# Node-update pass of the first layer: the vector-product sum split between VectorE and TensorE, and the first two `z1` matmuls of a block issued one block earlier

A Trainium2 kernel in raw Bass, reviewed for correctness before it was run.

## The reference

~~~python
import numpy as np
import jax
import jax.numpy as jnp
def _softmax(x, axis=-1):
    return jax.nn.softmax(x, axis=axis)
def _gelu(x):
    return jax.nn.gelu(x, approximate=True)
def _silu(x):
    return jax.nn.silu(x)
def _sigmoid(x):
    return jax.nn.sigmoid(x)
def _layernorm(x, axis=-1, eps=1e-05):
    m = jnp.mean(x, axis=axis, keepdims=True)
    v = jnp.var(x, axis=axis, keepdims=True)
    return (x - m) / jnp.sqrt(v + eps)
def _scatter_add(tgt, idx, src, axis=0):
    return tgt.at[idx].add(src)
def _segment_sum(src, seg, n):
    return jax.ops.segment_sum(src, seg, n)
kernel_name = 'mk_gnn_preln_d2_gnn_r8_570a43'
def setup_inputs(seed: int=0):
    np.random.seed(seed)
    _w = jnp.asarray
    def _rec_inputs():
        import jax
        import jax.numpy as jnp
        _gk = jax.random.key(seed)
        x = -1.686e-05 + 1 * jax.random.normal(jax.random.fold_in(_gk, 1), (6250, 160), jnp.float32)
        src = jax.random.randint(jax.random.fold_in(_gk, 2), (100000,), 0, 6250, jnp.int32)
        dst = jax.random.randint(jax.random.fold_in(_gk, 3), (100000,), 0, 6250, jnp.int32)
        _o = jnp.argsort(dst, stable=True)
        src = src[_o]
        dst = dst[_o]
        edge_attr_16 = 6.40344e-05 + 1.00026 * jax.random.normal(jax.random.fold_in(_gk, 11), (100000, 16), jnp.float32)
        edge_attr_4 = 0.0007022 + 0.999661 * jax.random.normal(jax.random.fold_in(_gk, 12), (100000, 4), jnp.float32)
        node_vec1 = -0.00915711 + 0.999674 * jax.random.normal(jax.random.fold_in(_gk, 14), (6250, 1), jnp.float32)
        return (x, src, dst, edge_attr_16, edge_attr_4, node_vec1)
    x, src, dst, edge_attr_16, edge_attr_4, node_vec1 = _rec_inputs()
    def _L0_gnn_setup():
        import jax, jax.numpy as jnp
        import numpy as np
        MUL0, MUL1 = (64, 32)
        INV_SQRT3 = 1.0 / np.sqrt(3.0)
        def _split(x):
            return (x[:, :MUL0], x[:, MUL0:].reshape(x.shape[0], MUL1, 3))
        def _merge(o0, o1):
            return jnp.concatenate([o0, o1.reshape(o1.shape[0], -1)], axis=-1)
        def _tp(x0, x1, y0, y1, w000, w011, w101, w110):
            fan0 = x0.shape[1] * y0.shape[1] + x1.shape[1] * y1.shape[1]
            fan1 = x0.shape[1] * y1.shape[1] + x1.shape[1] * y0.shape[1]
            out0 = (jnp.einsum('eu,ev,uvw->ew', x0, y0, w000) + INV_SQRT3 * jnp.einsum('euk,evk,uvw->ew', x1, y1, w110)) / np.sqrt(fan0)
            out1 = (jnp.einsum('eu,evk,uvw->ewk', x0, y1, w011) + jnp.einsum('euk,ev,uvw->ewk', x1, y0, w101)) / np.sqrt(fan1)
            return (out0, out1)
        def _lin(x0, x1, w0, w1):
            return (x0 @ w0 / np.sqrt(x0.shape[1]), jnp.einsum('euk,uv->evk', x1, w1) / np.sqrt(x1.shape[1]))
        key = jax.random.key(seed)
        ks = jax.random.split(key, 20)
        N, E = (6250, 62500)
        inp = {'node_features': jax.random.normal(ks[0], (N, MUL0 + 3 * MUL1), dtype=jnp.float32), 'edge_index': jax.random.randint(ks[1], (2, E), 0, N, dtype=jnp.int64), 'edge_attr_tensor': jax.random.normal(ks[2], (E, 4), dtype=jnp.float32), 'node_attr_scalar_raw': jax.random.normal(ks[3], (N, 1), dtype=jnp.float32), 'wm000': jax.random.normal(ks[4], (MUL0, 1, MUL0), dtype=jnp.float32), 'wm011': jax.random.normal(ks[5], (MUL0, 1, MUL1), dtype=jnp.float32), 'wm101': jax.random.normal(ks[6], (MUL1, 1, MUL1), dtype=jnp.float32), 'wm110': jax.random.normal(ks[7], (MUL1, 1, MUL0), dtype=jnp.float32), 'lm0': jax.random.normal(ks[8], (MUL0, MUL0), dtype=jnp.float32), 'lm1': jax.random.normal(ks[9], (MUL1, MUL1), dtype=jnp.float32), 'wu000': jax.random.normal(ks[10], (MUL0, MUL0, MUL0), dtype=jnp.float32), 'wu011': jax.random.normal(ks[11], (MUL0, MUL1, MUL1), dtype=jnp.float32), 'wu101': jax.random.normal(ks[12], (MUL1, MUL0, MUL1), dtype=jnp.float32), 'wu110': jax.random.normal(ks[13], (MUL1, MUL1, MUL0), dtype=jnp.float32), 'lu0': jax.random.normal(ks[14], (MUL0, MUL0), dtype=jnp.float32), 'lu1': jax.random.normal(ks[15], (MUL1, MUL1), dtype=jnp.float32)}
        return inp
    _L0_gnn_all = _L0_gnn_setup()
    _L0_gnn_in = {k: v for k, v in _L0_gnn_all.items() if k in ('wm000', 'wm011', 'wm101', 'wm110', 'lm0', 'lm1', 'wu000', 'wu011', 'wu101', 'wu110', 'lu0', 'lu1')}
    del _L0_gnn_all
    def _L1_gnn_setup():
        import jax, jax.numpy as jnp
        import numpy as np
        N_NODES = 12500
        N_EDGES = 100000
        MUL_S = 64
        MUL_V = 32
        DIM = MUL_S + 3 * MUL_V
        EDGE_SCALAR_DIM = 16
        ISQ3 = 1.0 / np.sqrt(3.0)
        ISQ2 = 1.0 / np.sqrt(2.0)
        def _forward(x, edge_index, edge_feat, edge_scalars, W_ss, W_sv, W_vs, W_vv, W_rad, b_rad, L_s, L_v):
            src, dst = (edge_index[0], edge_index[1])
            n = x.shape[0]
            xs = x[:, :MUL_S]
            xv = x[:, MUL_S:].reshape(n, MUL_V, 3)
            xs_e = xs[src]
            xv_e = xv[src]
            es = edge_feat[:, 0]
            ev = edge_feat[:, 1:4]
            out_s = (jnp.einsum('eu,uo->eo', xs_e * es[:, None], W_ss) / np.sqrt(MUL_S) + jnp.einsum('eud,ed,uo->eo', xv_e, ev, W_vv) * ISQ3 / np.sqrt(MUL_V)) * ISQ2
            out_v = (jnp.einsum('eu,ed,uv->evd', xs_e, ev, W_sv) * ISQ3 / np.sqrt(MUL_S) + jnp.einsum('eud,e,uv->evd', xv_e, es, W_vs) * ISQ3 / np.sqrt(MUL_V)) * ISQ2
            messages = jnp.concatenate([out_s, out_v.reshape(-1, 3 * MUL_V)], axis=1)
            scale = jax.nn.sigmoid(edge_scalars @ W_rad.T + b_rad)
            messages = messages * scale
            agg = jax.ops.segment_sum(messages, dst, num_segments=n)
            h = x + agg
            hs = h[:, :MUL_S]
            hv = h[:, MUL_S:].reshape(n, MUL_V, 3)
            ys = hs @ L_s / np.sqrt(MUL_S)
            yv = jnp.einsum('nud,uv->nvd', hv, L_v) / np.sqrt(MUL_V)
            return jnp.concatenate([ys, yv.reshape(n, 3 * MUL_V)], axis=1)
        key = jax.random.key(seed)
        ks = jax.random.split(key, 12)
        x = jax.random.normal(ks[0], (N_NODES, DIM), dtype=jnp.float32)
        edge_index = jax.random.randint(ks[1], (2, N_EDGES), 0, N_NODES, dtype=jnp.int64)
        edge_feat = jax.random.normal(ks[2], (N_EDGES, 4), dtype=jnp.float32)
        edge_scalars = jax.random.normal(ks[3], (N_EDGES, EDGE_SCALAR_DIM), dtype=jnp.float32)
        W_ss = jax.random.normal(ks[4], (MUL_S, MUL_S), dtype=jnp.float32)
        W_sv = jax.random.normal(ks[5], (MUL_S, MUL_V), dtype=jnp.float32)
        W_vs = jax.random.normal(ks[6], (MUL_V, MUL_V), dtype=jnp.float32)
        W_vv = jax.random.normal(ks[7], (MUL_V, MUL_S), dtype=jnp.float32)
        W_rad = jax.random.normal(ks[8], (DIM, EDGE_SCALAR_DIM), dtype=jnp.float32) / np.sqrt(EDGE_SCALAR_DIM)
        b_rad = jax.random.normal(ks[9], (DIM,), dtype=jnp.float32) * 0.1
        L_s = jax.random.normal(ks[10], (MUL_S, MUL_S), dtype=jnp.float32)
        L_v = jax.random.normal(ks[11], (MUL_V, MUL_V), dtype=jnp.float32)
        return {'x': x, 'edge_index': edge_index, 'edge_feat': edge_feat, 'edge_scalars': edge_scalars, 'W_ss': W_ss, 'W_sv': W_sv, 'W_vs': W_vs, 'W_vv': W_vv, 'W_rad': W_rad, 'b_rad': b_rad, 'L_s': L_s, 'L_v': L_v}
    _L1_gnn_all = _L1_gnn_setup()
    _L1_gnn_in = {k: v for k, v in _L1_gnn_all.items() if k in ('W_ss', 'W_sv', 'W_vs', 'W_vv', 'W_rad', 'b_rad', 'L_s', 'L_v')}
    del _L1_gnn_all
    return {'x': x, 'src': src, 'dst': dst, 'edge_attr_16': edge_attr_16, 'edge_attr_4': edge_attr_4, 'node_vec1': node_vec1, 'L0_gnn_wm000': _L0_gnn_in['wm000'], 'L0_gnn_wm011': _L0_gnn_in['wm011'], 'L0_gnn_wm101': _L0_gnn_in['wm101'], 'L0_gnn_wm110': _L0_gnn_in['wm110'], 'L0_gnn_lm0': _L0_gnn_in['lm0'], 'L0_gnn_lm1': _L0_gnn_in['lm1'], 'L0_gnn_wu000': _L0_gnn_in['wu000'], 'L0_gnn_wu011': _L0_gnn_in['wu011'], 'L0_gnn_wu101': _L0_gnn_in['wu101'], 'L0_gnn_wu110': _L0_gnn_in['wu110'], 'L0_gnn_lu0': _L0_gnn_in['lu0'], 'L0_gnn_lu1': _L0_gnn_in['lu1'], 'L1_gnn_W_ss': _L1_gnn_in['W_ss'], 'L1_gnn_W_sv': _L1_gnn_in['W_sv'], 'L1_gnn_W_vs': _L1_gnn_in['W_vs'], 'L1_gnn_W_vv': _L1_gnn_in['W_vv'], 'L1_gnn_W_rad': _L1_gnn_in['W_rad'], 'L1_gnn_b_rad': _L1_gnn_in['b_rad'], 'L1_gnn_L_s': _L1_gnn_in['L_s'], 'L1_gnn_L_v': _L1_gnn_in['L_v']}
def reference(x, src, dst, edge_attr_16, edge_attr_4, node_vec1, L0_gnn_wm000, L0_gnn_wm011, L0_gnn_wm101, L0_gnn_wm110, L0_gnn_lm0, L0_gnn_lm1, L0_gnn_wu000, L0_gnn_wu011, L0_gnn_wu101, L0_gnn_wu110, L0_gnn_lu0, L0_gnn_lu1, L1_gnn_W_ss, L1_gnn_W_sv, L1_gnn_W_vs, L1_gnn_W_vv, L1_gnn_W_rad, L1_gnn_b_rad, L1_gnn_L_s, L1_gnn_L_v):
    import jax
    import jax.numpy as jnp
    def _L0_gnn_ref(node_features, edge_index, edge_attr_tensor, node_attr_scalar_raw, wm000, wm011, wm101, wm110, lm0, lm1, wu000, wu011, wu101, wu110, lu0, lu1):
        import jax, jax.numpy as jnp
        import numpy as np
        MUL0, MUL1 = (64, 32)
        INV_SQRT3 = 1.0 / np.sqrt(3.0)
        def _split(x):
            return (x[:, :MUL0], x[:, MUL0:].reshape(x.shape[0], MUL1, 3))
        def _merge(o0, o1):
            return jnp.concatenate([o0, o1.reshape(o1.shape[0], -1)], axis=-1)
        def _tp(x0, x1, y0, y1, w000, w011, w101, w110):
            fan0 = x0.shape[1] * y0.shape[1] + x1.shape[1] * y1.shape[1]
            fan1 = x0.shape[1] * y1.shape[1] + x1.shape[1] * y0.shape[1]
            out0 = (jnp.einsum('eu,ev,uvw->ew', x0, y0, w000) + INV_SQRT3 * jnp.einsum('euk,evk,uvw->ew', x1, y1, w110)) / np.sqrt(fan0)
            out1 = (jnp.einsum('eu,evk,uvw->ewk', x0, y1, w011) + jnp.einsum('euk,ev,uvw->ewk', x1, y0, w101)) / np.sqrt(fan1)
            return (out0, out1)
        def _lin(x0, x1, w0, w1):
            return (x0 @ w0 / np.sqrt(x0.shape[1]), jnp.einsum('euk,uv->evk', x1, w1) / np.sqrt(x1.shape[1]))
        N = node_features.shape[0]
        row, col = (edge_index[0], edge_index[1])
        r_vec = edge_attr_tensor[:, :3]
        dist = edge_attr_tensor[:, 3:4]
        e0 = dist
        e1 = r_vec[:, None, :]
        xj0, xj1 = _split(node_features[col])
        m0, m1 = _tp(xj0, xj1, e0, e1, wm000, wm011, wm101, wm110)
        d0, d1 = _lin(xj0, xj1, lm0, lm1)
        msgs = _merge(m0 + d0, m1 + d1)
        agg = jax.ops.segment_sum(msgs, row, num_segments=N)
        a0, a1 = _split(agg)
        x0, x1 = _split(node_features)
        u0, u1 = _tp(x0, x1, a0, a1, wu000, wu011, wu101, wu110)
        ud0, ud1 = _lin(x0, x1, lu0, lu1)
        return node_features + _merge(u0 + ud0, u1 + ud1)
    def _L1_gnn_ref(x, edge_index, edge_feat, edge_scalars, W_ss, W_sv, W_vs, W_vv, W_rad, b_rad, L_s, L_v):
        import jax, jax.numpy as jnp
        import numpy as np
        N_NODES = 12500
        N_EDGES = 100000
        MUL_S = 64
        MUL_V = 32
        DIM = MUL_S + 3 * MUL_V
        EDGE_SCALAR_DIM = 16
        ISQ3 = 1.0 / np.sqrt(3.0)
        ISQ2 = 1.0 / np.sqrt(2.0)
        def _forward(x, edge_index, edge_feat, edge_scalars, W_ss, W_sv, W_vs, W_vv, W_rad, b_rad, L_s, L_v):
            src, dst = (edge_index[0], edge_index[1])
            n = x.shape[0]
            xs = x[:, :MUL_S]
            xv = x[:, MUL_S:].reshape(n, MUL_V, 3)
            xs_e = xs[src]
            xv_e = xv[src]
            es = edge_feat[:, 0]
            ev = edge_feat[:, 1:4]
            out_s = (jnp.einsum('eu,uo->eo', xs_e * es[:, None], W_ss) / np.sqrt(MUL_S) + jnp.einsum('eud,ed,uo->eo', xv_e, ev, W_vv) * ISQ3 / np.sqrt(MUL_V)) * ISQ2
            out_v = (jnp.einsum('eu,ed,uv->evd', xs_e, ev, W_sv) * ISQ3 / np.sqrt(MUL_S) + jnp.einsum('eud,e,uv->evd', xv_e, es, W_vs) * ISQ3 / np.sqrt(MUL_V)) * ISQ2
            messages = jnp.concatenate([out_s, out_v.reshape(-1, 3 * MUL_V)], axis=1)
            scale = jax.nn.sigmoid(edge_scalars @ W_rad.T + b_rad)
            messages = messages * scale
            agg = jax.ops.segment_sum(messages, dst, num_segments=n)
            h = x + agg
            hs = h[:, :MUL_S]
            hv = h[:, MUL_S:].reshape(n, MUL_V, 3)
            ys = hs @ L_s / np.sqrt(MUL_S)
            yv = jnp.einsum('nud,uv->nvd', hv, L_v) / np.sqrt(MUL_V)
            return jnp.concatenate([ys, yv.reshape(n, 3 * MUL_V)], axis=1)
        return _forward(x, edge_index, edge_feat, edge_scalars, W_ss, W_sv, W_vs, W_vv, W_rad, b_rad, L_s, L_v)
    edge_index = jnp.stack([src, dst])
    h = jnp.maximum(_layernorm(x, axis=-1), 0.0)
    x = x + _L0_gnn_ref(h, edge_index, edge_attr_4, node_vec1, L0_gnn_wm000, L0_gnn_wm011, L0_gnn_wm101, L0_gnn_wm110, L0_gnn_lm0, L0_gnn_lm1, L0_gnn_wu000, L0_gnn_wu011, L0_gnn_wu101, L0_gnn_wu110, L0_gnn_lu0, L0_gnn_lu1)
    h = jnp.maximum(_layernorm(x, axis=-1), 0.0)
    x = x + _L1_gnn_ref(h, edge_index, edge_attr_4, edge_attr_16, L1_gnn_W_ss, L1_gnn_W_sv, L1_gnn_W_vs, L1_gnn_W_vv, L1_gnn_W_rad, L1_gnn_b_rad, L1_gnn_L_s, L1_gnn_L_v)
    return x
_drawn_inputs = setup_inputs
def setup_inputs(seed=0):
    import zlib
    import numpy as np
    out = dict(_drawn_inputs(seed))
    spreads = {}
    factors = {'L1_gnn_b_rad': 6.324}
    for name, (base, spread) in spreads.items():
        noise = np.random.default_rng([zlib.crc32(name.encode()), seed]).standard_normal(out[name].shape)
        drawn = base * np.exp(spread * noise) if base else spread * noise
        out[name] = jnp.asarray(drawn.astype(out[name].dtype))
    for name, factor in factors.items():
        out[name] = (out[name] * factor).astype(out[name].dtype)
    return out
~~~

## The kernel before

This version passed the check below.

Parts that the change does not touch are left out, as marked.

~~~python
from contextlib import ExitStack
import concourse.bass as bass
from concourse import mybir
import numpy as np
P = 128
N, E = 6250, 100000
F, S, V = 160, 64, 32
NB = -(-N // P)
NBE = NB + NB % 2
NN = NB * P
EC = -(-E // P)
EN = EC * P
SW = 2 * P
SLOTS, RSLOTS = 4, 8
W = (EN + NB * (SW - 1)) // SW
W = -(-W // RSLOTS) * RSLOTS
TURNS = W // RSLOTS
Q = -(-W // P)
R0, R1 = 8, 32
CH = 17
PIECES = EC // CH
assert PIECES * CH == EC and PIECES % 2 == 0
A0 = F + F + 3 * S + 3 * V
HALF = A0 // 2
TM = V + 3 * V
TW = TM + F
KC = -(-A0 // P)
WB = 0
WT = KC * F
WU = WT + 2 * TM
WF = WU + F
WG = WF + 2 * F
WZ = WG + F
W110 = WZ + S
WS = W110 + 8 * S
C_ID, C_TRI, C_ONE, C_IOTA, C_WIN = 0, P, 2 * P, 3 * P, 4 * P
CW = 4 * P + Q
EPS = 1e-5
def program(nc, xin, rec0, rec1, key0, key1, wsmall, wscale, wbig, const, out):
    f32, i32 = mybir.dt.float32, mybir.dt.int32
    ALU, ACT, AX = mybir.AluOpType, mybir.ActivationFunctionType, mybir.AxisListType
    ds = bass.ds
    ctx = ExitStack()
    with ctx:
        ctx.enter_context(nc.allow_non_contiguous_dma(reason="short tables"))
        def sb(name, shape, dt=f32):
            return ctx.enter_context(nc.sbuf_tensor(name, shape, dt))
        def sem(name):
            return ctx.enter_context(nc.semaphore(name))
        hD = nc.dram_tensor("h_rows", [NN, F], f32).ap()
        tD = nc.dram_tensor("t_rows", [NN, TW], f32).ap()
        x2D = nc.dram_tensor("x2_rows", [NN, F], f32).ap()
        posD = [nc.dram_tensor(f"pos{l}", [P, EC], i32).ap() for l in range(2)]
        eD = [nc.dram_tensor(f"sorted{l}", [EN + SW, r], i32).ap() for l, r in ((0, R0), (1, R1))]
        tabD = [nc.dram_tensor(f"windows{l}", [2, Q * P], i32).ap() for l in range(2)]
        baseD = [nc.dram_tensor(f"bases{l}", [1, Q * P], f32).ap() for l in range(2)]
# ... lines 57 to 59 left out
        RW = 9600
# ... lines 61 to 70 left out
        ps = ctx.enter_context(nc.psum_tensor("ps", [P, 8, 512], f32))
# ... lines 72 to 88 left out
        in_key = [sem(f"in_key{l}") for l in range(2)]
        in_x, in_c, in_ws = sem("in_x"), sem("in_c"), sem("in_ws")
        cnt_ready, off_ready = sem("cnt_ready"), sem("off_ready")
        pos_ready, pos_stored = sem("pos_ready"), sem("pos_stored")
        tabs_ready, tabs_stored = sem("tabs_ready"), sem("tabs_stored")
        tail_ready, tail_stored = sem("tail_ready"), sem("tail_stored")
        var_ready, std_ready = sem("var_ready"), sem("std_ready")
        h_ready, h_stored = sem("h_ready"), sem("h_stored")
        acc_clear = sem("acc_clear")
        dv = sem("dv")
        dv_cnt = [sem(f"dv_cnt{l}") for l in range(2)]
        dv_rank = [sem(f"dv_rank{l}") for l in range(2)]
        dv_bn = sem("dv_bn")
        piece = [[sem(f"piece{l}{h}") for h in range(2)] for l in range(2)]
        sent = [[sem(f"sent{l}{h}") for h in range(2)] for l in range(2)]
        tab_in = sem("tab_in")
        pool_go = sem("pool_go")
        rec_in = [[sem(f"rec_in{l}{s}") for s in range(RSLOTS)] for l in range(2)]
        row_in = [[sem(f"row_in{l}{s}") for s in range(SLOTS)] for l in range(2)]
        key_done = [sem(f"key_done{l}") for l in range(2)]
        scaled = [sem(f"scaled{l}") for l in range(2)]
        built = [sem(f"built{l}") for l in range(2)]
        summed = [sem(f"summed{l}") for l in range(2)]
        added = [sem(f"added{l}") for l in range(2)]
        attr_t, attr_c, gate_mm, gate_done = sem("attr_t"), sem("attr_c"), sem("gate_mm"), sem("gate_done")
        z_in, z_sum, v_add, z_t, z_t_sb, z_mm = sem("z_in"), sem("z_sum"), sem("v_add"), sem("z_t"), sem("z_t_sb"), sem("z_mm")
        msg = sem("msg")
        wbig_in, u_x_in = sem("wbig_in"), sem("u_x_in")
        agg_c, agg_t, agg_t_sb, agg_mm, agg_sb = sem("agg_c"), sem("agg_t"), sem("agg_t_sb"), sem("agg_mm"), sem("agg_sb")
        h_t, h_t_sb, z1_mm, z1_used = sem("h_t"), sem("h_t_sb"), sem("z1_mm"), sem("z1_used")
        u_norm, u_fin = sem("u_norm"), sem("u_fin")
        w000_scaled = sem("w000_scaled")
        z0_prod, z0_t, z0_t_sb, z0_mm = sem("z0_prod"), sem("z0_t"), sem("z0_t_sb"), sem("z0_mm")
        g_done, g_t, g_t_sb = sem("g_done"), sem("g_t"), sem("g_t_sb")
        y_done, u_var, u_std, h2_done = sem("y_done"), sem("u_var"), sem("u_std"), sem("h2_done")
        h2_kept, h2_t, h2_t_sb, t_mm, t_sb = sem("h2_kept"), sem("h2_t"), sem("h2_t_sb"), sem("t_mm"), sem("t_sb")
        u_dve = sem("u_dve")
        u_t_out, u_x2_out = sem("u_t_out"), sem("u_x2_out")
        f_x_in, f_pe, f_act, f_dve, f_out = sem("f_x_in"), sem("f_pe"), sem("f_act"), sem("f_dve"), sem("f_out")
        xu = room[:, 0:SLOTS * 2 * A0].rearrange("p (s c f) -> p s c f", s=SLOTS, c=2)
        oh = room[:, SLOTS * 2 * A0:SLOTS * 2 * (A0 + P)].rearrange("p (s c f) -> p s c f", s=SLOTS, c=2)
        at[0] = 0
        def part(words):
            at[0] += words
            assert at[0] <= RW
            return room[:, at[0] - words:at[0]]
        tb = part(SLOTS * 2 * TW).rearrange("p (s c f) -> p s c f", s=SLOTS, c=2)
        oh1 = part(4 * 2 * P).rearrange("p (s c f) -> p s c f", s=4, c=2)
        sc = part(2 * 2 * 192).rearrange("p (s c f) -> p s c f", s=2, c=2)
        mg = part(4 * 2 * F).rearrange("p (s c f) -> p s c f", s=4, c=2)
        gt = part(4 * 2 * F).rearrange("p (s c f) -> p s c f", s=4, c=2)
        zq, vq = (part(2 * 3 * V).rearrange("p (c v d) -> p c v d", c=2, d=3) for _ in range(2))
        atr = part(2 * P).rearrange("p (s f) -> p s f", s=2)
        zT = part(2 * 2 * P).rearrange("p (s f) -> p s f", s=2)
        at[0] = 0
        w000 = part(S * S // 2)
        w1x1 = part(V * V)
        mb = part(3 * 512)
        pz = part(3 * 512)
        gT = part(1024)
        aT = part(KC * P)
        ab = aT[:, 0:A0]
        cat = part(P)
        aS = [part(F) for _ in range(2)]
        catT = [part(P) for _ in range(2)]
        x1T = [part(P) for _ in range(2)]
        xb, y = part(F), part(F)
# ... lines 156 to 176 left out
        def pairs(eng, node):
            node(0, 0, first=True)
            node(1, 1)
            with loop(eng, 1, (NB - 1) // 2) as i:
# ... lines 181 to 185 left out
        def send(sp, l):
# ... lines 187 to 195 left out
            for h in range(2):
                one(0, h, True)
            with loop(sp, 1, PIECES // 2) as j:
                for h in range(2):
                    one(j, h, False)
        def load_tables(sp, l):
            sp.wait_ge(tabs_stored, 48 * (l + 1))
# ... lines 203 to 220 left out
        def nodes_io(sp):
# ... lines 222 to 224 left out
            def one(b, first):
# ... lines 226 to 231 left out
                sp.dma_start(x2D[ds(b * P, P), :], y).then_inc(u_x2_out, 16)
            one(0, True)
            with loop(sp, 1, NB) as b:
                one(b, False)
            rows(NB - 1)
        @block.sync
# ... lines 238 to 339 left out
        def _(dve):
# ... lines 341 to 355 left out
            def ranks(l):
# ... lines 357 to 378 left out
                with loop(dve, 0, NBE // 2) as j:
                    for h in range(2):
# ... lines 381 to 383 left out
                        v.tensor_tensor_scan(run[h], ones[:, 0:1].to_broadcast((P, EC)), eq[h], off[:, ds(b, 1)],
                                             ALU.mult, ALU.add).then_inc(dv_rank[l], 1)
                        dve.wait_ge(dv_rank[l], n + 1)
                        v.tensor_scalar(eq[1 - h], blkf, iota[:, ds(b + 1, 1)], None, ALU.is_equal).then_inc(dv_rank[l], 1)
# ... lines 388 to 396 left out
                for q in range(Q):
                    i = cst[:, C_WIN + q:C_WIN + q + 1]
                    c.link(v.tensor_scalar(mask[:, 0:NB], wend[:, 0:NB], i, None, ALU.is_le))
                    c.link(v.tensor_reduce(wb_[:, q:q + 1], mask[:, 0:NB], AX.X, ALU.add))
                    c.link(v.tensor_tensor(mask[:, 0:NB], mask[:, 0:NB], pad[:, 0:NB], ALU.mult))
                    c.link(v.tensor_reduce(wpad[:, q:q + 1], mask[:, 0:NB], AX.X, ALU.add))
                c.link(v.scalar_tensor_tensor(wst, cst[:, C_WIN:C_WIN + Q], float(SW), wpad, ALU.mult, ALU.subtract))
                c.link(v.tensor_scalar(wst, wst, float(EN), None, ALU.min))
                c.link(v.tensor_scalar(wb_, wb_, float(NB - 1), None, ALU.min))
                c.link(v.tensor_scalar(wbase, wb_, -float(P), None, ALU.mult))
                c.link(v.tensor_copy(wsti, wst))
                c.link(v.tensor_copy(wbi, wb_))
# ... lines 409 to 411 left out
            dve.wait_ge(in_ws, 32)
            c.link(v.tensor_tensor(ws[:, :], ws[:, :], scl, ALU.mult))
            dve.wait_ge(in_x, 16)
            with loop(dve, 0, NB) as b:
# ... lines 416 to 419 left out
            c.link(v.tensor_tensor(mean, me, mo, ALU.add))
            c.link(v.tensor_scalar(mean, mean, 0.5, None, ALU.mult))
            c.link(v.tensor_tensor(tmpn, me, mean, ALU.subtract))
            c.link(v.tensor_tensor(tmpn, tmpn, tmpn, ALU.mult))
            c.link(v.tensor_tensor(var, ve, vo, ALU.add))
            c.link(v.tensor_scalar(var, var, 1.0 / F, EPS, ALU.mult, ALU.add))
            v.tensor_tensor(var, var, tmpn, ALU.add).then_inc(var_ready, 1)
            dve.wait_ge(std_ready, 1)
# ... lines 428 to 430 left out
            c.link(v.tensor_tensor(hS[:, :, :], xs, over(mean), ALU.subtract))
            c.link(v.tensor_tensor(hS[:, :, :], hS[:, :, :], over(rstd), ALU.mult))
            v.tensor_scalar(hS[:, :, :], hS[:, :, :], 0.0, None, ALU.max).then_inc(h_ready, 1)
            ranks(1)
# ... lines 435 to 445 left out
            def products(it, s):
# ... lines 447 to 452 left out
                v.tensor_tensor(x0r, xu[:, s4, :, 0:S].rearrange("p c (o u) -> p c o u", o=1).to_broadcast((P, 2, 3, S)),
                                rr.rearrange("p c (k o) -> p c k o", o=1).to_broadcast((P, 2, 3, S)), ALU.mult).then_inc(built[0], 1)
                x1r = xu[:, s4, :, 2 * F + 3 * S:A0].rearrange("p c (u k) -> p c u k", k=3)
                v.tensor_tensor(x1r, xu[:, s4, :, S:F].rearrange("p c (u k) -> p c u k", k=3),
                                rr.rearrange("p c (o k) -> p c o k", o=1).to_broadcast((P, 2, V, 3)), ALU.mult).then_inc(built[0], 1)
            def add(l, w, s):
                blk = dve.value_load(tab[0:1, ds(w + W, 1)], min_val=0, max_val=NB - 1)
# ... lines 460 to 467 left out
            def edges0(it, s):
                products(it, s)
                if not (isinstance(it, int) and it == 0 and s == 0):
                    add(0, it * RSLOTS + s - 1, s - 1)
            window_turns(dve, edges0)
            add(0, W - 1, W - 1)
            dve.wait_ge(added[0], W)
            dve.wait_ge(wbig_in, 16)
            v.tensor_scalar(w000, w000, 5120.0 ** -0.5, None, ALU.mult).then_inc(w000_scaled, 1)
            U_DVE, U_FIN = 5, 7
            def finish(b, k, first=False):
                po = ps[:, 7, 0:F]
                if k == 0:
                    dve.wait_ge(u_x_in, (b + 1) * 16)
                    v.tensor_tensor(xb, xb, hS[:, ds(b, 1), :].rearrange("p b f -> p (b f)"), ALU.add).then_inc(u_fin, 1)
                elif k == 1:
                    dve.wait_ge(z0_mm, b * 8 + 8)
# ... lines 485 to 488 left out
                    v.scalar_tensor_tensor(y[:, S:F].rearrange("p (w k) -> p k w", k=3),
                                           o1s.rearrange("p (k w) -> p k w", k=3), 1.0 / 64,
                                           po[:, S:F].rearrange("p (w k) -> p k w", k=3), ALU.mult, ALU.add).then_inc(u_fin, 1)
                    dve.wait_ge(u_fin, b * U_FIN + 1)
                    v.tensor_tensor(y[:, 0:S], po[:, 0:S], xb[:, 0:S], ALU.add).then_inc(u_fin, 1)
                elif k == 2:
                    dve.wait_ge(u_fin, b * U_FIN + 3)
                    v.tensor_tensor(y[:, S:F], y[:, S:F], xb[:, S:F], ALU.add).then_inc(y_done, 1)
                elif k == 3:
                    dve.wait_ge(y_done, b + 1)
                    v.memset(jk, 0.0).then_inc(u_fin, 1)
                    v.bn_stats(st6, y).then_inc(u_fin, 1)
                elif k == 4:
                    dve.wait_ge(u_fin, b * U_FIN + 5)
                    v.memset(jk, 0.0).then_inc(u_fin, 1)
                    v.bn_aggr(mv[:, 0:2], st6).then_inc(u_fin, 1)
                elif k == 5:
                    dve.wait_ge(u_fin, b * U_FIN + 7)
                    v.tensor_scalar(mv[:, 2:3], mv[:, 1:2], EPS, None, ALU.add).then_inc(u_var, 1)
            def normalised(b, k):
                if k == 0:
                    dve.wait_ge(u_std, b + 1)
                    v.reciprocal(mv[:, 3:4], mv[:, 2:3]).then_inc(u_norm, 1)
                elif k == 1:
                    dve.wait_ge(u_norm, b * 2 + 1)
                    v.tensor_scalar(hb, y, mv[:, 0:1], mv[:, 3:4], ALU.subtract, ALU.mult).then_inc(u_norm, 1)
                else:
                    dve.wait_ge(u_norm, b * 2 + 2)
                    v.tensor_scalar(hb, hb, 0.0, None, ALU.max).then_inc(h2_done, 1)
            def node(b, p, first=False):
                n = Steps(u_dve, b * U_DVE)
                def after(step):
                    dve.wait_ge(u_dve, n.start + step)
                x1 = hS[:, ds(b, 1), S:F].rearrange("p b (u k) -> p (b u) k", k=3)
                a1 = aS[p][:, S:F].rearrange("p (u k) -> p u k", k=3)
                def z0_product(j):
                    if j < 3:
                        dve.wait_ge(g_t, b * 2 + 2)
                    else:
                        dve.wait_ge(z0_t, b * 8 + j - 2)
                    v.tensor_tensor(pz[:, 512 * (j % 3):512 * (j % 3) + 512].rearrange("p (u v) -> p u v", v=S),
                                    hS[:, ds(b, 1), 8 * j:8 * j + 8].rearrange("p b (u o) -> p (b u) o", o=1).to_broadcast((P, 8, S)),
                                    aS[p][:, 0:S].rearrange("p (o v) -> p o v", o=1).to_broadcast((P, 8, S)),
                                    ALU.mult).then_inc(z0_prod, 1)
                def g_product(half):
                    if half:
                        dve.wait_ge(g_t, b * 2 + 1)
                    elif not first:
                        dve.wait_ge(z0_t, b * 8)
                    v.tensor_tensor(pz.rearrange("p (k u v) -> p k u v", k=3, v=V),
                                    x1[:, 16 * half:16 * half + 16, :].rearrange("p (u o) k -> p k u o", o=1).to_broadcast((P, 3, 16, V)),
                                    a1.rearrange("p (o v) k -> p k o v", o=1).to_broadcast((P, 3, 16, V)),
                                    ALU.mult).then_inc(g_done, 1)
                def out1(u):
                    dve.wait_ge(z1_mm, b * 4 + u + 1)
                    if u:
                        after(u)
                    lo = 16 * (u // 2)
                    cf = (a1, x1)[u % 2][:, lo:lo + 16, :].rearrange("p (u o) k -> p k u o", o=1)
                    v.tensor_tensor(mb.rearrange("p (k j w) -> p k j w", k=3, w=V),
                                    ps[:, u % 2, :].rearrange("p (o j w) -> p o j w", o=1, w=V).to_broadcast((P, 3, 16, V)),
                                    cf.to_broadcast((P, 3, 16, V)), ALU.mult).then_inc(z1_used, 1)
                def out1_sum(u):
                    dve.wait_ge(z1_used, b * 4 + u + 1)
                    n.inc(v.tensor_reduce(o1[:, u * 3 * V:(u + 1) * 3 * V].rearrange("p (k w) -> p k w", k=3),
                                          mb.rearrange("p (k j w) -> p k w j", k=3, w=V), AX.X, ALU.add))
                def behind(part, k):
                    if not first:
                        part(b - 1, k)
                dve.wait_ge(agg_sb, b + 1)
                g_product(0)
                behind(finish, 0)
                out1(0)
                if not first:
                    finish(b - 1, 1, isinstance(b, int) and b == 1)
                out1_sum(0)
                behind(finish, 2)
                g_product(1)
                behind(finish, 3)
                out1(1)
                behind(finish, 4)
                out1_sum(1)
                behind(finish, 5)
                z0_product(0)
                z0_product(1)
                behind(normalised, 0)
                out1(2)
                behind(normalised, 1)
                z0_product(2)
                behind(normalised, 2)
                z0_product(3)
                out1_sum(2)
                z0_product(4)
                z0_product(5)
                out1(3)
                z0_product(6)
                z0_product(7)
                out1_sum(3)
                if not first:
                    dve.wait_ge(y_done, b)
                after(4)
                n.inc(v.tensor_reduce(o1s, o1.rearrange("p (u c) -> p c u", u=4), AX.X, ALU.add))
                assert n.n == U_DVE, n.n
            pairs(dve, node)
            for k in range(6):
                finish(NB - 1, k)
            for k in range(3):
                normalised(NB - 1, k)
            dve.wait_ge(tab_in, 96)
            dve.wait_ge(h2_kept, NB)
            c.link(v.memset(acc1, 0.0))
            def factors(it, s):
# ... lines 601 to 604 left out
                at_least(dve, z_sum, w)
                v.tensor_tensor(zq, tb[:, s4, :, TM + S:TW].rearrange("p c (v d) -> p c v d", d=3), ev, ALU.mult).then_inc(z_in, 1)
                at_least(dve, v_add, w)
                v.tensor_tensor(vq, tb[:, s4, :, 0:V].rearrange("p c (v o) -> p c v o", o=1).to_broadcast((P, 2, V, 3)),
                                ev, ALU.mult).then_inc(z_in, 1)
                dve.wait_ge(z_in, w * 2 + 1)
                at_least(dve, z_t, w - 1)
# ... lines 612 to 619 left out
            def gated(w, s):
# ... lines 621 to 623 left out
                v.tensor_tensor(mg[:, s4, :, 0:S], ps[:, 6 + t2, 0:2 * S].rearrange("p (c u) -> p c u", c=2),
                                gt[:, s4, :, 0:S], ALU.mult).then_inc(msg, 1)
                dve.wait_ge(v_add, w + 1)
                v.tensor_tensor(mg[:, s4, :, S:F], mg[:, s4, :, S:F], gt[:, s4, :, S:F], ALU.mult).then_inc(msg, 1)
            def edges1(it, s):
                w = it * RSLOTS + s
                start = isinstance(it, int) and it == 0
                factors(it, s)
                if not (start and s < 1):
                    gated(w - 1, s - 1)
                if not (start and s < 2):
                    add(1, w - 2, s - 2)
            window_turns(dve, edges1)
# ... lines 637 to 640 left out
            def last(b, first):
# ... lines 642 to 651 left out
                n.inc(v.tensor_tensor(fo, ps[:, 7, 0:F], fx, ALU.add))
            last(0, True)
            with loop(dve, 1, NB) as b:
                last(b, False)
        @block.scalar
        def _(act):
# ... lines 658 to 672 left out
            window_turns(act, dist)
            def copy_sums(b, first=False):
                h = hS[:, ds(b, 1), :].rearrange("p b f -> p (b f)")
                if not first:
# ... lines 677 to 683 left out
                a.activation(aT[0:A0 - 4 * P, 4 * P:5 * P], ps[0:A0 - 4 * P, 6, 0:P], ACT.Copy).then_inc(agg_t_sb, 1)
            def copy_aggregates(b, p, first=False):
                act.wait_ge(agg_mm, b + 1)
                a.activation(cat[:, 0:S], ps[:, 5, 0:S], ACT.Copy)
                if not first:
                    act.wait_ge(z1_used, b * 4 - 4)
                    act.wait_ge(z0_mm, b * 8 - 8)
                a.activation(aS[p], ps[:, 5, 0:F], ACT.Copy).then_inc(agg_sb, 1)
            def copy_factors(b, p):
                act.wait_ge(h_t, b + 1)
                a.activation(catT[p], ps[:, 6, 0:P], ACT.Copy)
                a.activation(x1T[p][0:3 * V, :], ps[0:3 * V, 6, P:2 * P], ACT.Copy).then_inc(h_t_sb, 1)
            def std(b):
                act.wait_ge(u_var, b + 1)
                a.activation(mv[:, 2:3], mv[:, 2:3], ACT.Sqrt).then_inc(u_std, 1)
            def copy_h2(b):
# ... lines 700 to 702 left out
                a.activation(hS[:, ds(b, 1), :].rearrange("p b f -> p (b f)"), hb, ACT.Copy).then_inc(h2_kept, 1)
            def copy_rows(b, first=False):
                act.wait_ge(t_mm, b + 1)
                if not first:
                    act.wait_ge(u_t_out, b * 16)
                a.activation(tS[:, TM:TW], hb, ACT.Copy)
                a.activation(tS[:, 0:TM], ps[:, 6, 0:TM], ACT.Copy).then_inc(t_sb, 1)
            def node(b, p, first=False):
                last = isinstance(b, int) and b == NB - 1
                def g_copy(half):
                    act.wait_ge(g_t, b * 2 + half + 1)
                    if not first:
                        act.wait_ge(z0_mm, b * 8)
                    a.activation(gT[:, half * 512:half * 512 + 512], ps[:, 4, :], ACT.Copy).then_inc(g_t_sb, 1)
                def z0_copy(j):
                    act.wait_ge(z0_t, b * 8 + j + 1)
                    if not (first and j < 2):
                        act.wait_ge(z0_mm, b * 8 + j - 1)
                    a.activation(cT[j % 2], ps[:, 2 + j % 2, :], ACT.Copy).then_inc(z0_t_sb, 1)
# ... lines 722 to 733 left out
                for j in range(8):
                    z0_copy(j)
                    if j == 3 and not first:
                        copy_h2(b - 1)
                    if j == 5 and not first:
                        copy_rows(b - 1, isinstance(b, int) and b == 1)
            act.wait_ge(added[0], W)
            copy_sums(0, True)
            copy_aggregates(0, 0, True)
            copy_factors(0, 0)
            pairs(act, node)
# ... lines 745 to 757 left out
            def edges1(it, s):
                w, s4, t2 = it * RSLOTS + s, s % SLOTS, s % 2
                nxt = not (isinstance(it, int) and w == W - 1)
                act.wait_ge(row_in[1][s4], (it * 2 + s // SLOTS + 1) * 32)
                at_least(act, z_t, w - 1)
# ... lines 763 to 784 left out
        def _(pe):
            t = nc.tensor
            def flip(dst, src):
                return t.matmul(dst, src, ident, start=True, stop=True)
            def turn(dst, src):
                return t.transpose(dst, src, ident)
            pe.wait_ge(in_c, 16)
            for l in range(2):
                pe.wait_ge(cnt_ready, l + 1)
                t.matmul(ps[:, 0, 0:NBE], tri, cnt, start=True, stop=True)
                t.matmul(ps[:, 0, 64:64 + NBE], ones, cnt, start=True, stop=True).then_inc(off_ready, 1)
            def sums(it, s):
                w, s4 = it * RSLOTS + s, s % SLOTS
# ... lines 798 to 803 left out
                                        xu[:, s4, cc, j * HALF:(j + 1) * HALF], start=(cc == 0), stop=(cc == 1))
                last.then_inc(summed[0], 1)
            window_turns(pe, sums)
            pe.wait_ge(added[0], W)
            pe.wait_ge(wbig_in, 16)
            def sums_t(b):
                pe.wait_ge(agg_c, b + 1)
                for k in range(KC):
                    n = min(P, A0 - k * P)
                    last = turn(ps[0:n, 5 + k // 4, (k % 4) * P:(k % 4) * P + P], ab[:, k * P:k * P + n])
                last.then_inc(agg_t, 1)
            def aggregate(b):
                pe.wait_ge(agg_t_sb, b + 1)
                for k in range(KC):
                    n = min(P, A0 - k * P)
                    last = t.matmul(ps[:, 5, 0:F], aT[0:n, k * P:(k + 1) * P], ws[0:n, WB + k * F:WB + (k + 1) * F],
                                    start=(k == 0), stop=(k == KC - 1))
                last.then_inc(agg_mm, 1)
            def factors_t(b):
                pe.wait_ge(agg_sb, b + 1)
                turn(ps[:, 6, 0:P], cat)
                turn(ps[0:3 * V, 6, P:2 * P], x1b).then_inc(h_t, 1)
            def h2_flips(b):
                pe.wait_ge(h2_done, b + 1)
                turn(ps[:, 5, 0:P], hb[:, 0:P])
                turn(ps[0:V, 5, P:2 * P], hb[:, P:F]).then_inc(h2_t, 1)
            def rows(b):
                pe.wait_ge(h2_t_sb, b + 1)
                t.matmul(ps[:, 6, 0:TM], hT[:, 0:P], ws[:, WT:WT + TM], start=True, stop=False)
                t.matmul(ps[:, 6, 0:TM], hT[0:V, P:2 * P], ws[0:V, WT + TM:WT + 2 * TM], start=False, stop=True).then_inc(t_mm, 1)
            def node(b, p, first=False):
                last_block = isinstance(b, int) and b == NB - 1
                def z1(u):
                    if not (first and u < 2):
                        pe.wait_ge(z1_used, b * 4 + u - 1)
                    lo = (S, 0)[u % 2]
                    t.matmul(ps[:, u % 2, :], catT[p][lo:lo + S, :], w1x1[lo:lo + S, (u // 2) * 512:(u // 2) * 512 + 512],
                             start=True, stop=True).then_inc(z1_mm, 1)
                def g_turned(half):
                    pe.wait_ge(g_done, b * 2 + half + 1)
                    if half or not first:
                        pe.wait_ge(g_t_sb, b * 2 + half)
                    for c in range(4):
                        for k in range(3):
                            last = t.matmul(ps[:, 4, c * P:c * P + P], pz[:, k * 512 + c * P:k * 512 + c * P + P], ident,
                                            start=(k == 0), stop=(k == 2))
                    last.then_inc(g_t, 1)
                def z0_turned(j):
                    pe.wait_ge(z0_prod, b * 8 + j + 1)
                    if not (first and j < 2):
                        pe.wait_ge(z0_t_sb, b * 8 + j - 1)
                    for c in range(4):
                        last = turn(ps[:, 2 + j % 2, c * P:c * P + P], pz[:, 512 * (j % 3) + c * P:512 * (j % 3) + c * P + P])
                    last.then_inc(z0_t, 1)
                def z0_product(j):
                    pe.wait_ge(z0_t_sb, b * 8 + j + 1)
                    for c in range(4):
                        m = j * 4 + c
                        last = t.matmul(ps[:, 7, 0:S], cT[j % 2][:, c * P:c * P + P], w000[:, m * S:(m + 1) * S],
                                        start=False, stop=(m == 31))
                    last.then_inc(z0_mm, 1)
                pe.wait_ge(h_t_sb, b + 1)
                z1(0)
                z1(1)
                if not last_block:
                    if not first and not (isinstance(b, int) and b == 1):
                        pe.wait_ge(t_sb, b - 1)
                    sums_t(b + 1)
                g_turned(0)
                if not last_block:
                    aggregate(b + 1)
                g_turned(1)
                if not last_block:
                    factors_t(b + 1)
                else:
                    pe.wait_ge(t_sb, b - 1)
                z1(2)
                z0_turned(0)
                z0_turned(1)
                z1(3)
                z0_turned(2)
                if not first:
                    pe.wait_ge(y_done, b)
                t.matmul(ps[:, 7, S:F], x1T[p][0:3 * V, :], ws[0:3 * V, WU + S:WU + F], start=True, stop=True)
                t.matmul(ps[:, 7, 0:S], catT[p][S:P, :], ws[S:P, WU:WU + S], start=True, stop=False)
                pe.wait_ge(g_t_sb, b * 2 + 2)
                for k in range(8):
                    t.matmul(ps[:, 7, 0:S], gT[:, k * P:(k + 1) * P], ws[:, W110 + k * S:W110 + (k + 1) * S],
                             start=False, stop=False)
                if first:
                    pe.wait_ge(w000_scaled, 1)
                for j in range(8):
                    z0_product(j)
                    if j < 5:
                        z0_turned(j + 3)
                    if j == 1 and not first:
                        h2_flips(b - 1)
                    if j == 2 and not first:
                        if not last_block:
                            pe.wait_ge(h_t_sb, b + 2)
                        rows(b - 1)
            sums_t(0)
            aggregate(0)
            factors_t(0)
            pairs(pe, node)
            pe.wait_ge(t_sb, NB - 1)
            h2_flips(NB - 1)
            rows(NB - 1)
            def attributes(it, w, s):
                pe.wait_ge(rec_in[1][s], (it + 1) * 16)
                at_least(pe, attr_c, w)
                flip(ps[0:2 * R1, 4, 0:P], rw1[:, s, :].bitcast(f32)).then_inc(attr_t, 1)
            def gate(w, s):
                pe.wait_ge(attr_c, w + 1)
                at_least(pe, gate_done, w)
                for cc in range(2):
                    k = slice(cc * R1, (cc + 1) * R1)
                    last = t.matmul(ps[:, 2 + cc, 0:F], atr[k, s % 2, :], ws[k, WG:WG + F], start=True, stop=True)
                last.then_inc(gate_mm, 1)
            def sums1(w, s):
                pe.wait_ge(msg, 2 * (w + 1))
                pe.wait_ge(built[1], w + 1)
                at_least(pe, added[1], w - 1)
                for cc in range(2):
                    last = t.matmul(ps[:, s % 2, 0:F], oh1[:, s % SLOTS, cc, :], mg[:, s % SLOTS, cc, :],
                                    start=(cc == 0), stop=(cc == 1))
                last.then_inc(summed[1], 1)
            def edges1(it, s):
                w, t2 = it * RSLOTS + s, s % 2
                nxt = not (isinstance(it, int) and w == W - 1)
                if nxt:
                    attributes(it + (s + 1) // RSLOTS, w + 1, (s + 1) % RSLOTS)
                pe.wait_ge(scaled[1], (w + 1) * 2)
                pe.wait_ge(z_sum, w + 1)
                at_least(pe, z_t_sb, w)
# ... lines 939 to 945 left out
                for cc in range(2):
                    last = t.matmul(ps[:, 6 + t2, cc * S:(cc + 1) * S], zT[0:S + V, t2, cc * P:(cc + 1) * P],
                                    ws[0:S + V, WZ:WZ + S], start=True, stop=True)
                last.then_inc(z_mm, 1)
                if not (isinstance(it, int) and w == 0):
                    sums1(w - 1, s - 1)
            pe.wait_ge(t_sb, NB)
# ... lines 953 to 955 left out
            sums1(W - 1, W - 1)
            def last_block(b, first):
                pe.wait_ge(f_dve, b * 2 + 1)
                if not first:
# ... lines 960 to 962 left out
                pe.wait_ge(f_act, b + 1)
                t.matmul(ps[:, 7, 0:F], fT[:, 0:P], ws[:, WF:WF + F], start=True, stop=False)
                t.matmul(ps[:, 7, 0:F], fT[0:V, P:2 * P], ws[0:V, WF + F:WF + 2 * F], start=False, stop=True).then_inc(f_pe, 1)
            pe.wait_ge(gate_done, W)
            last_block(0, True)
            with loop(pe, 1, NB) as b:
                last_block(b, False)
_ORDER = ["x", "rec0", "rec1", "key0", "key1", "wsmall", "wscale", "wbig", "const"]
def constants():
# ... lines 972 to 1013 left out
def kernel(**inputs):
# ... lines 1015 to 1041 left out
    place(wscale, None, None, None, one((V * V, S), r3 * 5120.0 ** -0.5), S ** -0.5, V ** -0.5, m, m, m, m * r3,
          S ** -0.5, V ** -0.5, r2 * S ** -0.5, r2 * r3 * S ** -0.5, r2 * r3 * V ** -0.5, r2 * r3 * V ** -0.5,
          one((F, 16), 1.0), one((F,), 1.0), S ** -0.5, V ** -0.5)
    half = S * S // 2
    wbig = _np.zeros((P, half + V * V), _np.float32)
    wbig[:, 0:half] = g[p0 + "wu000"].reshape(S * S // P, P, S).transpose(1, 0, 2).reshape(P, half)
    wbig[0:S, half:] = g[p0 + "wu101"].transpose(1, 0, 2).reshape(S, V * V)
    wbig[S:P, half:] = g[p0 + "wu011"].reshape(S, V * V)
    arrays = {"x": x, "rec0": rec0.reshape(P, EC * R0), "rec1": rec1.reshape(P, EC * R1), "key0": src.reshape(P, EC),
              "key1": dst.reshape(P, EC), "wsmall": wsmall, "wscale": wscale, "wbig": wbig, "const": constants()}
    nc = _bacc.Bacc("TRN2", target_bir_lowering=False, num_devices=1)
    args = [nc.dram_tensor(f"in_{n}", arrays[n].shape, _mybir.dt.from_np(arrays[n].dtype), kind="ExternalInput").ap()
            for n in _ORDER]
    o = nc.dram_tensor("out_0", (NN, F), _mybir.dt.float32, kind="ExternalOutput").ap()
# ... lines 1056 to 1059 left out
~~~

## The change

The change takes work off TensorE in the per-block node update. VectorE adds the first two of the three component products in `pz`, so the identity matmuls of `g_turned` accumulate two slices instead of three. A new semaphore `g_made` orders product and sum, and `g_done` now marks the sum. The matmuls `z1(0)` and `z1(1)` of block b+1 also move into the tail of block b, so that VectorE finds their results ready when it starts the next block.

~~~diff
--- before.py
+++ after.py
@@ -115,9 +115,9 @@
         msg = sem("msg")
         wbig_in, u_x_in = sem("wbig_in"), sem("u_x_in")
         agg_c, agg_t, agg_t_sb, agg_mm, agg_sb = sem("agg_c"), sem("agg_t"), sem("agg_t_sb"), sem("agg_mm"), sem("agg_sb")
         h_t, h_t_sb, z1_mm, z1_used = sem("h_t"), sem("h_t_sb"), sem("z1_mm"), sem("z1_used")
-        u_norm, u_fin = sem("u_norm"), sem("u_fin")
+        u_norm, u_fin, g_made = sem("u_norm"), sem("u_fin"), sem("g_made")
         w000_scaled = sem("w000_scaled")
         z0_prod, z0_t, z0_t_sb, z0_mm = sem("z0_prod"), sem("z0_t"), sem("z0_t_sb"), sem("z0_mm")
         g_done, g_t, g_t_sb = sem("g_done"), sem("g_t"), sem("g_t_sb")
         y_done, u_var, u_std, h2_done = sem("y_done"), sem("u_var"), sem("u_std"), sem("h2_done")
@@ -537,9 +537,12 @@
                         dve.wait_ge(z0_t, b * 8)
                     v.tensor_tensor(pz.rearrange("p (k u v) -> p k u v", k=3, v=V),
                                     x1[:, 16 * half:16 * half + 16, :].rearrange("p (u o) k -> p k u o", o=1).to_broadcast((P, 3, 16, V)),
                                     a1.rearrange("p (o v) k -> p k o v", o=1).to_broadcast((P, 3, 16, V)),
-                                    ALU.mult).then_inc(g_done, 1)
+                                    ALU.mult).then_inc(g_made, 1)
+                def g_sum(half):
+                    dve.wait_ge(g_made, b * 2 + half + 1)
+                    v.tensor_tensor(pz[:, 0:512], pz[:, 0:512], pz[:, 512:1024], ALU.add).then_inc(g_done, 1)
                 def out1(u):
                     dve.wait_ge(z1_mm, b * 4 + u + 1)
                     if u:
                         after(u)
@@ -557,15 +560,17 @@
                         part(b - 1, k)
                 dve.wait_ge(agg_sb, b + 1)
                 g_product(0)
                 behind(finish, 0)
+                g_sum(0)
                 out1(0)
                 if not first:
                     finish(b - 1, 1, isinstance(b, int) and b == 1)
                 out1_sum(0)
                 behind(finish, 2)
                 g_product(1)
                 behind(finish, 3)
+                g_sum(1)
                 out1(1)
                 behind(finish, 4)
                 out1_sum(1)
                 behind(finish, 5)
@@ -830,22 +835,22 @@
             def rows(b):
                 pe.wait_ge(h2_t_sb, b + 1)
                 t.matmul(ps[:, 6, 0:TM], hT[:, 0:P], ws[:, WT:WT + TM], start=True, stop=False)
                 t.matmul(ps[:, 6, 0:TM], hT[0:V, P:2 * P], ws[0:V, WT + TM:WT + 2 * TM], start=False, stop=True).then_inc(t_mm, 1)
+            def z1(b, p, u, first=False):
+                if not first:
+                    pe.wait_ge(z1_used, b * 4 + u - 1)
+                lo = (S, 0)[u % 2]
+                t.matmul(ps[:, u % 2, :], catT[p][lo:lo + S, :], w1x1[lo:lo + S, (u // 2) * 512:(u // 2) * 512 + 512],
+                         start=True, stop=True).then_inc(z1_mm, 1)
             def node(b, p, first=False):
                 last_block = isinstance(b, int) and b == NB - 1
-                def z1(u):
-                    if not (first and u < 2):
-                        pe.wait_ge(z1_used, b * 4 + u - 1)
-                    lo = (S, 0)[u % 2]
-                    t.matmul(ps[:, u % 2, :], catT[p][lo:lo + S, :], w1x1[lo:lo + S, (u // 2) * 512:(u // 2) * 512 + 512],
-                             start=True, stop=True).then_inc(z1_mm, 1)
                 def g_turned(half):
                     pe.wait_ge(g_done, b * 2 + half + 1)
                     if half or not first:
                         pe.wait_ge(g_t_sb, b * 2 + half)
                     for c in range(4):
-                        for k in range(3):
+                        for k in (0, 2):
                             last = t.matmul(ps[:, 4, c * P:c * P + P], pz[:, k * 512 + c * P:k * 512 + c * P + P], ident,
                                             start=(k == 0), stop=(k == 2))
                     last.then_inc(g_t, 1)
                 def z0_turned(j):
@@ -861,11 +866,8 @@
                         m = j * 4 + c
                         last = t.matmul(ps[:, 7, 0:S], cT[j % 2][:, c * P:c * P + P], w000[:, m * S:(m + 1) * S],
                                         start=False, stop=(m == 31))
                     last.then_inc(z0_mm, 1)
-                pe.wait_ge(h_t_sb, b + 1)
-                z1(0)
-                z1(1)
                 if not last_block:
                     if not first and not (isinstance(b, int) and b == 1):
                         pe.wait_ge(t_sb, b - 1)
                     sums_t(b + 1)
@@ -876,12 +878,12 @@
                 if not last_block:
                     factors_t(b + 1)
                 else:
                     pe.wait_ge(t_sb, b - 1)
-                z1(2)
+                z1(b, p, 2)
                 z0_turned(0)
                 z0_turned(1)
-                z1(3)
+                z1(b, p, 3)
                 z0_turned(2)
                 if not first:
                     pe.wait_ge(y_done, b)
                 t.matmul(ps[:, 7, S:F], x1T[p][0:3 * V, :], ws[0:3 * V, WU + S:WU + F], start=True, stop=True)
@@ -893,8 +895,12 @@
                 if first:
                     pe.wait_ge(w000_scaled, 1)
                 for j in range(8):
                     z0_product(j)
+                    if j == 5 and not last_block:
+                        pe.wait_ge(h_t_sb, b + 2)
+                        z1(b + 1, 1 - p, 0)
+                        z1(b + 1, 1 - p, 1)
                     if j < 5:
                         z0_turned(j + 3)
                     if j == 1 and not first:
                         h2_flips(b - 1)
@@ -904,8 +910,11 @@
                         rows(b - 1)
             sums_t(0)
             aggregate(0)
             factors_t(0)
+            pe.wait_ge(h_t_sb, 1)
+            z1(0, 0, 0, True)
+            z1(0, 0, 1, True)
             pairs(pe, node)
             pe.wait_ge(t_sb, NB - 1)
             h2_flips(NB - 1)
             rows(NB - 1)
~~~

## The check

The check is the build for the chip, then a run in the instruction-level simulator with its race detector on. The run must end, and the outputs must be finite and agree with the reference within bounds. The ways it can end:

A. it passes
B. a data race: two accesses to the same memory (SBUF, PSUM or DRAM) that nothing orders, a PSUM bank conflict among them
C. a semaphore race: a wait that different increments can meet, or an increment or clear that is not ordered with a wait and can change what the wait sees
D. deadlock or hang: instructions wait on each other for ever, whether the build finds the cycle, the simulator stops, or the run times out
E. NaN or inf turns up in an output or on the way
F. wrong values: finite, but they differ from the reference by more than the check allows
G. a read of memory that was never written or still holds another tile's data, or an access out of bounds
H. the build refuses the kernel: no space, an operand or instruction that the hardware rules do not allow, or a check of the builder such as low-precision accumulation
I. the chip stops the program with an error

## The review, before the run

**`pz` contents.** The view `"p (k u v) -> p k u v"` with k=3 and 16·32 elements per component puts component k at `k * 512`. `g_sum` adds `512:1024` into `0:512`, and PE reads k = 0 and 2, so it gets (k0+k1)+k2. `start=(k == 0), stop=(k == 2)` still opens and closes each group. The in-place add overlaps exactly, and the fp32 reassociation is harmless.

**`pz` ordering.**
- The Trainium skill (VectorE: DVE Perf Modes) warns that program order on VectorE does not make a read after write safe. `g_sum` closes this with `dve.wait_ge(g_made, b * 2 + half + 1)`. There are two increments per block, all from VectorE.
- PE reads slice 2, which `g_product` wrote, after waiting on `g_done` only. `g_done` comes from `g_sum`, which waited on `g_made`, so the order is transitive.
- `g_product(1)` overwrites `pz` after `g_t >= 2b+1`. That follows `g_turned(0)`, which follows `g_sum(0)`.
- `z0_product(0..2)` wait for `g_t >= 2b+2`. The next `g_product(0)` waits for `z0_t >= b * 8`. Both hold.

**Delay of `g_done`.** `g_sum(0)` now follows `finish(b-1, 0)`, which waits on the load of x for block b-1. The IO code is partly hidden. Even if that load sits behind the row store of block b-2, the store needs only `copy_rows(b-2)` in node b-1, before PE reaches `g_turned(0)` of block b. `finish(b-1, 3)` waits only on VectorE's own `y_done`. No cycle appears.

**Banks 0 and 1.** `z1` of global index m needs `z1_used >= m-1`.
- For block b+1, u=0 this is 4b+3, so `out1(2)` has read bank 0.
- For u=1 it is 4b+4, so `out1(3)` has read bank 1.
- At j == 5 PE has already passed `z0_turned(7)`, which needs `z0_product(7)`. VectorE issues that after `out1(3)`, so the wait cannot stall for ever.
- The seed calls `z1(0, 0, 0, True)` and `z1(0, 0, 1, True)` follow the waits on `added[0]` and `wbig_in`.

**`z1_mm` count.** Two seeds, then 2, 3 and the next block's 0, 1 keep the order 4b+u. Node 47 supplies block 48, and `not last_block` stops there, giving 4·49 increments. `out1` still waits for 4b+u+1.

**The removed wait at the head of `node`.** `pe.wait_ge(h_t_sb, b + 1)` also protected bank 6, because `sums_t(b+1)` overwrites what `copy_factors(b)` reads. It guarded `x1T[p]` and `catT[p]` too. This is the place that deserves the least trust. The replacement is `pe.wait_ge(h_t_sb, b + 2)` in node b-1, which is the same value b+1, and `pe.wait_ge(h_t_sb, 1)` before block 0. PE executes both earlier in its stream, so every guard survives. For later blocks the j == 2 branch already waited on that value.

**`catT`.** `z1(b+1, 1 - p, …)` reads the buffer that `copy_factors(b+1)` filled. Its next writer, `copy_factors(b+3)`, waits on `h_t >= b+4`, signalled two nodes later on PE. Parity at the tail is 47→p=1, 48→p=0, which assumes the hidden lines of `pairs` alternate p.

**Accumulation in bank 7.** The early `z1` matmuls fall between `start=False` matmuls of bank 7. The Trainium skill (PSUM — Partial Sum Buffer) confines a starting matmul's clear to its own bank, so the running sum is untouched. Bank 4's column groups still run one after another.

**Build.** One more semaphore brings the visible total to about 118 of the 256 on the core, of which some are reserved. The operand shapes are ordinary, and `z1` is defined before use. No new buffer is allocated.

Chances: A 91%, B 3%, C 1%, D 2%, E 0.5%, F 1%, G 0.5%, H 0.5%, I 0.5%.

Forecast: A.

## The result

The version passed the check.

## Why

The change moves an add onto VectorE, removes one wait and issues two matmuls per block earlier. It holds because each dependency that moved has a wait that covers it.

**Sum in `pz`.** `g_product` writes three slices and increments `g_made`. `g_sum` waits with `dve.wait_ge(g_made, b * 2 + half + 1)`, adds slice 1 into slice 0 and increments `g_done`. PE waits on `g_done`, so slice 2, written by the product, is covered through `g_sum`.

Three slips would break this (all not run):
- Without the `g_made` wait, the add could read products that have not landed.
- With `g_done` left on the product and `g_sum` waiting on `g_done` instead of `g_made`, PE could read slice 0 during the add.
- With `range(3)` kept, slice 1 would count twice, which gives wrong values.

**Reuse of `pz`.** `g_product(1)` waits for `g_t` at 2b+1. PE signals that after the turn that waited for `g_sum(0)`, so neither the add nor PE still needs the old products.

**The removed `pe.wait_ge(h_t_sb, b + 1)`.** It kept `z1` from reading `catT` early, and it kept `sums_t(b + 1)` from overwriting bank 6 under `copy_factors(b)`. The value survives: node b-1 executes `pe.wait_ge(h_t_sb, b + 2)` with its own b, which equals b+1 for the next block. Block 0 has `pe.wait_ge(h_t_sb, 1)` ahead of the seeds.

For node 0 the wait at j == 5 is new, since the branch at j == 2 needs `not first`. It is met because `factors_t(1)` stands earlier in node 0 on PE, provided ScalarE reaches `copy_factors(1)` before it needs later work from PE. That call is in lines left out. Later nodes already waited for the same value at j == 2 in the version that passed before.

**Banks 0 and 1.** For block b+1, `z1` waits for `z1_used` at 4b+3 and 4b+4, the counts at which `out1(2)` and `out1(3)` have read banks 0 and 1. PE issued `z1(b, p, 3)` and `z0_turned(2)` before the loop over j, so VectorE can reach `out1(3)`. Had the early calls stood directly before `z1(b, p, 3)`, the second would wait for `out1(3)`, which VectorE issues after `z0_product(5)`, and that needs `z0_turned(2)`, still behind the early calls on PE: a hang (not run). The wait of `out1(3)` on `z1_mm` would not hold it back there, because the first early call would already raise that count to 4b+4.

**Counts and buffers.** `z1_mm` still rises in the order 4b+u: two seeds, then 2, 3 and the next block's 0, 1. With NB = 49, `not last_block` stops the early issue at the end, so the total stays 4·49. The index `1 - p` picks the buffer of the next block; `p` there would read the present block's factors and give wrong values (not run).

**Bank 7.** The early matmuls start groups in banks 0 and 1, so the open sum in bank 7 keeps its state.

The pass does not show whether the change saves time. It also does not isolate any one of these guards, since no run with one left out is shown.

## On a chip

The pass gives no time on the chip, so whether the extra VectorE add costs less than the four saved matmuls per half is open; nothing shown settles it. The Trainium skill's PSUM — Partial Sum Buffer page says the chip raises a collision error, without stalling, when two engines touch one bank and quadrant at once. The code answers that with semaphores, but no chip run is shown.

## The review in hindsight

The forecast was right. The deciding step was to ask what else the removed `pe.wait_ge(h_t_sb, b + 1)` had protected, namely bank 6 and `x1T[p]` as well as `catT[p]`, and then to find the same count earlier in PE's stream. The arithmetic on `z1_used`, 4b+3 and 4b+4, closed the other serious doubt.

One gap is real but small. The review notes that for later blocks the branch at j == 2 already waited on the value, yet it does not follow node 0, where that branch is skipped and the wait at j == 5 is new. `factors_t(1)` earlier in node 0 supplies PE's part; the place of ScalarE's copy is in lines left out. The review also says the alternation of `p` in `pairs` is an assumption, which is fair, since part of that code is left out.

## What to carry to other kernels

When a wait is removed or moved, list every buffer and bank it guarded, not only the operand of the instruction beside it, and find for each what still orders it, for example an earlier wait on the same semaphore, of at least the same count, in the same engine's stream. When work is issued one trip early, recompute the counts for the first, middle and last trip, the buffer parity, and the place of the early call among the instructions its wait depends on. When one VectorE step is split into two and the second half reads what the first wrote, put a wait or an explicit drain between the halves even on one engine, and move the completion signal to the second half.
